# A change to a kernel

A Trainium2 kernel in raw Bass. Each change is traced through the code before it is run; then its result is given, and at the end why.

## The inputs

From the reference program:

~~~python
kernel_name = 'mk_rec_standalone_d1_rec_r8_fbc810'
_drawn_inputs = setup_inputs
def setup_inputs(seed: int=0):
    np.random.seed(seed)
    _w = jnp.asarray
    def _rec_inputs():
        import jax
        import jax.numpy as jnp
        _rk = jax.random.key(seed)
        r_target_key = -0.00154741 + 1.00114 * jax.random.normal(jax.random.fold_in(_rk, 1), (512, 64), jnp.float32)
        r_item_keys = -0.00010897 + 0.999902 * jax.random.normal(jax.random.fold_in(_rk, 2), (512, 200, 64), jnp.float32)
        r_item_values = 0.000157846 + 1.00013 * jax.random.normal(jax.random.fold_in(_rk, 3), (512, 200, 64), jnp.float32)
        r_mask = jax.random.randint(jax.random.fold_in(_rk, 4), (512, 200), 0, 2, jnp.int32)
        return (r_target_key, r_item_keys, r_item_values, r_mask)
    r_target_key, r_item_keys, r_item_values, r_mask = _rec_inputs()
    def _L0_rec_setup():
        import jax, jax.numpy as jnp
        import numpy as np
        B, L, D = (512, 200, 64)
        key = jax.random.key(seed)
        ks = jax.random.split(key, 7)
        target_key = jax.random.normal(ks[0], (B, D), dtype=jnp.float32)
        item_keys = jax.random.normal(ks[1], (B, L, D), dtype=jnp.float32)
        item_values = jax.random.normal(ks[2], (B, L, D), dtype=jnp.float32)
        mask = jax.random.randint(ks[3], (B, L), 0, 2, dtype=jnp.int32)
        scale = 1.0 / np.sqrt(D)
        W_target = jax.random.uniform(ks[4], (D, D), jnp.float32, -scale, scale)
        W_item = jax.random.uniform(ks[5], (D, D), jnp.float32, -scale, scale)
        W_value = jax.random.uniform(ks[6], (D, D), jnp.float32, -scale, scale)
        return {'target_key': target_key, 'item_keys': item_keys, 'item_values': item_values, 'mask': mask, 'W_target': W_target, 'W_item': W_item, 'W_value': W_value}
    _L0_rec_all = _L0_rec_setup()
    _L0_rec_in = {k: v for k, v in _L0_rec_all.items() if k in ('W_target', 'W_item', 'W_value')}
    del _L0_rec_all
    return {'r_target_key': r_target_key, 'r_item_keys': r_item_keys, 'r_item_values': r_item_values, 'r_mask': r_mask, 'L0_rec_W_target': _L0_rec_in['W_target'], 'L0_rec_W_item': _L0_rec_in['W_item'], 'L0_rec_W_value': _L0_rec_in['W_value']}
def setup_inputs(seed=0):
    import zlib
    import numpy as np
    out = dict(_drawn_inputs(seed))
    spreads = {}
    factors = {}
    for name, (base, spread) in spreads.items():
        noise = np.random.default_rng([zlib.crc32(name.encode()), seed]).standard_normal(out[name].shape)
        drawn = base * np.exp(spread * noise) if base else spread * noise
        out[name] = jnp.asarray(drawn.astype(out[name].dtype))
    for name, factor in factors.items():
        out[name] = (out[name] * factor).astype(out[name].dtype)
    return out
~~~

## The kernel

This version passes the check below.

~~~python
from contextlib import ExitStack
import concourse.bass as bass
from concourse import mybir
ALU = mybir.AluOpType
ACT = mybir.ActivationFunctionType
F32 = mybir.dt.float32
AX_X = mybir.AxisListType.X
P = 128
GRP = 4
GU = P // GRP
NT = 2
QUADS = GU // 4
QUADS_T = QUADS // NT
OCT = 8
OCTS = GU // OCT
OCTS_T = OCTS // NT
PAIRS_T = GU // 2 // NT
FULL = 128
HALF = 64
EIGHTH = 8
REPS = P // EIGHTH
PITCH_Q = GU + 4
PITCH_O = GU + OCT
PITCH_OH = GU + 2 * OCT
PITCH_P = GU + 2
LATE = GU // NT
MASKED = 1.0e8
ROUND = 16
def masked_attention_kernel(nc, first, keys, values_a, values_b, out):
    B, D = out.shape
    L = FULL + HALF + EIGHTH
    NBLK = B // P
    VB = 2 * D
    OB = OCT * D
    QB = 2 * L
    KCOLS = QUADS_T * GRP * QB
    W_TARGET = KCOLS
    W_ITEM = W_TARGET + D
    TARGETS = W_ITEM + D
    W_VALUE = TARGETS + B // 2
    MASK = W_VALUE + D
    FIRST = MASK + NBLK * L
    assert tuple(first.shape) == (P, FIRST)
    assert 2 * D == P and B == 4 * P
    A_HALF = OB
    A_FULL = A_HALF + GRP * OB
    A_COLS = A_FULL + OCTS_T * GRP * OB
    B_FULL = GRP * OB
    B_COLS = B_FULL + OCTS_T * GRP * OB
    CUTS = (0, 5, 7, PAIRS_T)
    out_blocks = out.rearrange("(n u) d -> n u d", u=P)
    with ExitStack() as ctx:
        def sb(name, shape, dt=F32):
            return ctx.enter_context(nc.sbuf_tensor(name, shape, dt))
        def psum(name, shape):
            return ctx.enter_context(nc.psum_tensor(name, shape, F32))
        def sem(name):
            return ctx.enter_context(nc.semaphore(name))
        key_room = sb("key_room", [P, KCOLS + FIRST])
        first_tile = key_room[:, KCOLS:]
        key_slot = (key_room[:, KCOLS:2 * KCOLS], key_room[:, 0:KCOLS])
        w_target = first_tile[:, W_TARGET:W_ITEM]
        w_item = first_tile[:, W_ITEM:TARGETS]
        targets = first_tile[:, TARGETS:W_VALUE]
        w_value_twice = first_tile[:, W_VALUE:MASK]
        mask = first_tile[:, MASK:FIRST].bitcast(mybir.dt.int32)
        value_a = sb("value_a", [P, A_COLS])
        value_b = sb("value_b", [P, B_COLS])
        w_both = sb("w_both", [P, 2 * D])
        mask_bias = sb("mask_bias", [P, NBLK, L])
        ident = sb("ident", [P, P])
        own_parity = sb("own_parity", [P, P // 2, 2])
        own_octet = sb("own_octet", [P, GRP, NT, OCTS_T, OCT])
        place_in_quad = sb("place_in_quad", [P, 4])
        in_pair = sb("in_pair", [P, 2])
        in_octet = sb("in_octet", [P, OCT])
        sta_query = sb("sta_query", [P, GRP, QUADS, PITCH_Q])
        sta_full = sb("sta_full", [P, GRP, OCTS, PITCH_O])
        sta_half = sb("sta_half", [P, GRP, NT, PITCH_OH])
        sta_eighth = sb("sta_eighth", [P, P])
        late_full = sb("late_full", [P, GRP, LATE + PAIRS_T * PITCH_P])
        second_biased = sb("second_biased", [P, L])
        biased = sb("biased", [P, L])
        neg_max = sb("neg_max", [P, 1])
        expd = sb("expd", [P, L])
        half_twice = sb("half_twice", [P, 2, HALF])
        eighth_again = sb("eighth_again", [P, REPS, EIGHTH])
        exp_sum = sb("exp_sum", [P, NBLK])
        inv_sum = sb("inv_sum", [P, NBLK])
        context_slots = sb("context_slots", [P, OCT, D])
        context = sb("context", [P, D])
        context_late = sb("context_late", [P, 2, D])
        context_t = sb("context_t", [P, P])
        result = sb("result", [P, NBLK, D])
        ps_query = [psum(f"ps_query{h}", [P, B // 2]) for h in range(2)]
        ps_scores = psum("ps_scores", [P, 512])
        ps_turn_full = psum("ps_turn_full", [P, 512])
        ps_turn_rest = psum("ps_turn_rest", [P, 512])
        ps_context = psum("ps_context", [P, 512])
        ps_late = psum("ps_late", [P, 512])
        ps_small = psum("ps_small", [P, 512])
        ps_full_t = ps_turn_full[:, 0:P]
        ps_half_t = ps_turn_rest[:, 0:P]
        ps_eighth_t = ps_turn_rest[:, P:2 * P]
        ps_w_both = ps_small[:, 256:256 + 2 * D]
        ps_context_t = ps_small[:, 0:P]
        ps_project = ps_small[:, P:P + D]
        s_key = [sem(f"s_key{s}") for s in range(NT)]
        s_value = [sem(f"s_value{s}") for s in range(NT)]
        s_value_piece = [sem(f"s_value_piece{c}") for c in range(len(CUTS))]
        s_key_used = sem("s_key_used")
        s_value_used = sem("s_value_used")
        s_fill = sem("s_fill")
        s_ident = sem("s_ident")
        s_parity = sem("s_parity")
        s_own = sem("s_own")
        s_places = sem("s_places")
        s_query_zero = sem("s_query_zero")
        s_full_zero = sem("s_full_zero")
        s_half_zero = sem("s_half_zero")
        s_late_zero = sem("s_late_zero")
        s_both = sem("s_both")
        s_both_copied = sem("s_both_copied")
        s_query = sem("s_query")
        s_sta_query = sem("s_sta_query")
        s_mask_bias = sem("s_mask_bias")
        s_second = sem("s_second")
        s_biased = sem("s_biased")
        s_neg_max = sem("s_neg_max")
        s_exp = sem("s_exp")
        s_half_twice = sem("s_half_twice")
        s_eighth_again = sem("s_eighth_again")
        s_inv_sum = sem("s_inv_sum")
        s_turn_full = sem("s_turn_full")
        s_turn_rest = sem("s_turn_rest")
        s_sta_full = sem("s_sta_full")
        s_sta_rest = sem("s_sta_rest")
        s_late_done = sem("s_late_done")
        s_late_full = sem("s_late_full")
        s_slots = sem("s_slots")
        s_context = sem("s_context")
        s_context_late = sem("s_context_late")
        s_context_t = sem("s_context_t")
        s_context_t_copied = sem("s_context_t_copied")
        s_project = sem("s_project")
        s_result = sem("s_result")
        s_stored = sem("s_stored")
        block = ctx.enter_context(nc.Block())
        @block.sync
        def _(sp):
            for n in range(NBLK):
                for s in range(NT):
                    if n > 0:
                        sp.wait_ge(s_key_used, NT * (n - 1) + s + 1)
                    if n == 0 and s == 0:
                        sp.dma_start(first_tile, first).then_inc(s_key[s], 16)
                    else:
                        sp.dma_start(key_slot[s], keys[n * NT + s - 1]).then_inc(s_key[s], 16)
                if n > 0:
                    sp.wait_ge(s_value_used, NT * (n - 1) + 1)
                sp.dma_start(value_a[:], values_a[n]).then_inc(s_value[0], 16)
                if n > 0:
                    sp.wait_ge(s_value_used, NT * n)
                if n < NBLK - 1:
                    sp.dma_start(value_b[:], values_b[n]).then_inc(s_value[1], 16)
                else:
                    begin = 0
                    for c, cut in enumerate(CUTS):
                        end = B_FULL + cut * GRP * VB
                        sp.dma_start(value_b[:, begin:end], values_b[n][:, begin:end]).then_inc(s_value_piece[c], 16)
                        begin = end
        @block.gpsimd
        def _(pool):
            nc.gpsimd.memset(ident[:], 0.0).then_inc(s_fill, 1)
            pool.wait_ge(s_fill, 1)
            nc.gpsimd.affine_select(out=ident[:], in_=ident[:], compare_op=ALU.not_equal, fill=1.0, base=0,
                                    pattern=[[-1, P]], channel_multiplier=1).then_inc(s_ident, 1)
            nc.gpsimd.memset(sta_full[:], 0.0).then_inc(s_full_zero, 1)
            nc.gpsimd.memset(sta_half[:], 0.0).then_inc(s_half_zero, 1)
            nc.gpsimd.memset(own_octet[:], 1.0).then_inc(s_fill, 1)
            pool.wait_ge(s_fill, 2)
            def keep_rows(tile, columns, first_row, done):
                base, pattern = first_row
                nc.gpsimd.affine_select(out=columns, in_=columns, compare_op=ALU.is_ge, fill=0.0, base=-base,
                                        pattern=[[-step, count] for step, count in pattern],
                                        channel_multiplier=1).then_inc(s_fill, 1)
                pool.wait_ge(s_fill, done)
                nc.gpsimd.affine_select(out=columns, in_=columns, compare_op=ALU.is_ge, fill=0.0,
                                        base=base + EIGHTH - 1, pattern=[[step, count] for step, count in pattern],
                                        channel_multiplier=-1).then_inc(s_own, 1)
            octet_rows = [[OCTS_T * EIGHTH, GRP], [EIGHTH, OCTS_T], [0, OCT]]
            keep_rows(own_octet, own_octet[:, :, 0], (0, octet_rows), 3)
            keep_rows(own_octet, own_octet[:, :, 1], (HALF, octet_rows), 4)
            nc.gpsimd.memset(late_full[:], 0.0).then_inc(s_late_zero, 1)
            for n in range(NBLK):
                pool.wait_ge(s_exp, ROUND * (n + 1))
                if n > 0:
                    pool.wait_ge(s_turn_rest, n)
                nc.gpsimd.tensor_copy(half_twice[:], expd[:, FULL:FULL + HALF].unsqueeze(1).to_broadcast([P, 2, HALF])) \
                    .then_inc(s_half_twice, ROUND)
        @block.scalar
        def _(act):
            act.wait_ge(s_both, 2)
            nc.scalar.mul(w_both[:], ps_w_both, float(D) ** -0.5).then_inc(s_both_copied, 1)
            def place_odd_queries(n):
                if n == 0:
                    act.wait_ge(s_query_zero, 1)
                    act.wait_ge(s_query, 1)
                else:
                    act.wait_ge(s_query, 1)
                    act.wait_ge(s_key_used, NT * n)
                users = ps_query[n // 2][D:P, n % 2 * P:(n % 2 + 1) * P].rearrange("p (g i b e) -> p g i b e", g=GRP, b=2, e=2)
                nc.scalar.copy(sta_query[D:P, :, :, 1:4:2], users[:, :, :, :, 1]).then_inc(s_sta_query, ROUND // 2)
            def exponentials(n):
                act.wait_ge(s_neg_max, n + 1)
                if n > 0:
                    act.wait_ge(s_turn_full, n)
                    act.wait_ge(s_half_twice, ROUND * n)
                    act.wait_ge(s_eighth_again, ROUND * n)
                nc.scalar.activation(expd[:], biased[:], ACT.Exp, bias=neg_max[:, 0:1], scale=1.0,
                                     accum_out=exp_sum[:, n:n + 1]).then_inc(s_exp, ROUND)
            def place_full(n):
                if n == 0:
                    act.wait_ge(s_full_zero, 1)
                act.wait_ge(s_turn_full, n + 1)
                nc.scalar.copy(sta_full[:, :, :, 0:OCT], ps_full_t.rearrange("p (g o x) -> p g o x", g=GRP, x=OCT)) \
                    .then_inc(s_sta_full, ROUND)
            def place_late_full():
                act.wait_ge(s_late_zero, 1)
                nc.scalar.copy(
                    late_full[:, :, LATE:].rearrange("p g (i c) -> p g i c", c=PITCH_P)[:, :, :, 0:2],
                    ps_full_t.rearrange("p (g s i e) -> p g s i e", g=GRP, s=NT, e=2)[:, :, 1]).then_inc(s_late_full, 1)
            def copy_context_t(n):
                act.wait_ge(s_context_t, n + 1)
                if n > 0:
                    act.wait_ge(s_project, n)
                nc.scalar.copy(context_t[0:D, :], ps_context_t[0:D, :]).then_inc(s_context_t_copied, ROUND)
            def finish(n):
                act.wait_ge(s_project, n + 1)
                act.wait_ge(s_inv_sum, n + 1)
                nc.scalar.activation(result[:, n, :], ps_project, ACT.Copy, scale=inv_sum[:, n:n + 1]) \
                    .then_inc(s_result, 1)
                act.wait_ge(s_result, n + 1)
                act.dma_start(out_blocks[n], result[:, n, :]).then_inc(s_stored, 16)
            place_odd_queries(0)
            for n in range(NBLK - 1):
                exponentials(n)
                place_full(n)
                place_odd_queries(n + 1)
                copy_context_t(n)
                finish(n)
            exponentials(NBLK - 1)
            place_full(NBLK - 1)
            place_late_full()
            finish(NBLK - 1)
            act.wait_ge(s_stored, 16 * NBLK)
        @block.vector
        def _(dve):
            nc.vector.memset(sta_query[:], 0.0).then_inc(s_query_zero, 1)
            for e in range(2):
                nc.vector.memset(own_parity[e * D:(e + 1) * D, :, e], 1.0).then_inc(s_parity, 1)
                nc.vector.memset(own_parity[e * D:(e + 1) * D, :, 1 - e], 0.0).then_inc(s_parity, 1)
            dve.wait_ge(s_ident, 1)
            nc.vector.tensor_reduce(place_in_quad[:], ident[:].rearrange("p (q c) -> p c q", c=4), AX_X, ALU.add) \
                .then_inc(s_places, 1)
            nc.vector.tensor_reduce(in_octet[:], ident[:].rearrange("p (o x) -> p x o", x=OCT), AX_X, ALU.add) \
                .then_inc(s_places, 1)
            dve.wait_ge(s_places, 2)
            nc.vector.tensor_reduce(in_pair[:], place_in_quad[:].rearrange("p (b e) -> p b e", e=2), AX_X, ALU.add) \
                .then_inc(s_places, 1)
            def place_even_queries(n):
                if n == 0:
                    dve.wait_ge(s_query_zero, 1)
                    dve.wait_ge(s_query, 1)
                else:
                    dve.wait_ge(s_query, 1)
                    dve.wait_ge(s_key_used, NT * n)
                users = ps_query[n // 2][0:D, n % 2 * P:(n % 2 + 1) * P].rearrange("p (g i b e) -> p g i b e", g=GRP, b=2, e=2)
                nc.vector.tensor_copy(sta_query[0:D, :, :, 0:4:2], users[:, :, :, :, 0]).then_inc(s_sta_query, ROUND // 2)
            def shift(n):
                dve.wait_ge(s_key_used, NT * (n + 1))
                if n == 0:
                    dve.wait_ge(s_mask_bias, 1)
                    dve.wait_ge(s_places, 3)
                else:
                    dve.wait_ge(s_exp, ROUND * n)
                nc.vector.scalar_tensor_tensor(second_biased[:], ps_scores[:, L:2 * L], in_pair[:, 1:2],
                                               mask_bias[:, n, :], ALU.mult, ALU.add).then_inc(s_second, 1)
                dve.wait_ge(s_second, n + 1)
                nc.vector.scalar_tensor_tensor(biased[:], ps_scores[:, 0:L], in_pair[:, 0:1],
                                               second_biased[:], ALU.mult, ALU.add).then_inc(s_biased, 1)
                dve.wait_ge(s_biased, n + 1)
                nc.vector.tensor_reduce(neg_max[:], biased[:], AX_X, ALU.max, negate=True).then_inc(s_neg_max, 1)
            def repeat_eighth(n):
                dve.wait_ge(s_exp, ROUND * (n + 1))
                if n > 0:
                    dve.wait_ge(s_turn_rest, n)
                nc.vector.tensor_copy(eighth_again[:],
                                      expd[:, FULL + HALF:L].unsqueeze(1).to_broadcast([P, REPS, EIGHTH])) \
                    .then_inc(s_eighth_again, ROUND)
            def place_rest(n):
                if n == 0:
                    dve.wait_ge(s_half_zero, 1)
                    dve.wait_ge(s_own, 2)
                dve.wait_ge(s_turn_rest, n + 1)
                halves = ps_half_t.rearrange("p (g s o x) -> p g s o x", g=GRP, s=NT, x=OCT)
                nc.vector.tensor_copy(sta_half[0:HALF, :, :, 0:OCT], halves[0:HALF, :, :, 0]) \
                    .then_inc(s_sta_rest, ROUND // 4)
                nc.vector.tensor_copy(sta_half[HALF:P, :, :, OCT:2 * OCT], halves[HALF:P, :, :, 1]) \
                    .then_inc(s_sta_rest, ROUND // 4)
                nc.vector.tensor_tensor(sta_eighth[:], ps_eighth_t, own_octet[:].rearrange("p g s o x -> p (g s o x)"),
                                        ALU.mult).then_inc(s_sta_rest, ROUND // 2)
            def invert_sum(n):
                dve.wait_ge(s_exp, ROUND * (n + 1))
                nc.vector.reciprocal(inv_sum[:, n:n + 1], exp_sum[:, n:n + 1]).then_inc(s_inv_sum, 1)
            def take_context(n):
                dve.wait_ge(s_value_used, NT * (n + 1))
                if n > 0:
                    dve.wait_ge(s_context, ROUND * n)
                    dve.wait_ge(s_context_t, n)
                nc.vector.tensor_tensor(context_slots[:], ps_context[:].rearrange("p (x d) -> p x d", x=OCT),
                                        in_octet[:].unsqueeze(2).to_broadcast([P, OCT, D]), ALU.mult) \
                    .then_inc(s_slots, 1)
                dve.wait_ge(s_slots, n + 1)
                nc.vector.tensor_reduce(context[:], context_slots[:].rearrange("p x d -> p d x"), AX_X, ALU.add) \
                    .then_inc(s_context, ROUND)
            def add_late():
                dve.wait_ge(s_context, ROUND * NBLK)
                dve.wait_ge(s_late_done, 1)
                nc.vector.tensor_tensor(context_late[:], ps_late[:, 0:VB].rearrange("p (e d) -> p e d", e=2),
                                        context[:].unsqueeze(1).to_broadcast([P, 2, D]), ALU.add) \
                    .then_inc(s_context_late, 1)
            def keep_own_late():
                dve.wait_ge(s_parity, 4)
                dve.wait_ge(s_project, NBLK - 1)
                dve.wait_ge(s_context_t, NBLK)
                nc.vector.tensor_tensor(context_t[:], ps_context_t, own_parity[:].rearrange("p i e -> p (i e)"),
                                        ALU.mult).then_inc(s_context_t_copied, ROUND)
            place_even_queries(0)
            dve.wait_ge(s_key[0], 16)
            nc.vector.tensor_scalar(mask_bias[:].rearrange("p n l -> p (n l)"), mask, -1.0, MASKED, ALU.add, ALU.mult).then_inc(s_mask_bias, 1)
            for n in range(NBLK):
                shift(n)
                repeat_eighth(n)
                place_rest(n)
                invert_sum(n)
                if n < NBLK - 1:
                    place_even_queries(n + 1)
                take_context(n)
            add_late()
            keep_own_late()
        @block.tensor
        def _(pe):
            pe.wait_ge(s_key[0], 16)
            for h in range(2):
                rows = slice(h * D, (h + 1) * D)
                nc.tensor.matmul(ps_w_both[rows, :], w_target[rows, :],
                                 w_item[rows, :].unsqueeze(1).to_broadcast([D, 2, D]),
                                 start=True, stop=True).then_inc(s_both, 1)
            pe.wait_ge(s_both_copied, 1)
            for h in range(2):
                rows = slice(h * D, (h + 1) * D)
                last = nc.tensor.matmul(ps_query[h][:], w_both[rows, :], targets[rows, :], start=True, stop=True)
            last.then_inc(s_query, 1)
            def window(sta, g, i):
                return sta[:, g].rearrange("p i c -> p (i c)")[:, i * GU:(i + 1) * GU]
            def score(done):
                for s in range(NT):
                    pe.wait_ge(s_key[s], done)
                    if s == 0:
                        pe.wait_ge(s_sta_query, done)
                    for k in range(QUADS_T):
                        for g in range(GRP):
                            c = (k * GRP + g) * QB
                            last = nc.tensor.matmul(
                                ps_scores[g * GU:(g + 1) * GU, 0:QB], window(sta_query, g, s * QUADS_T + k),
                                key_slot[s][:, c:c + QB], start=s == 0 and k == 0,
                                stop=s == NT - 1 and k == QUADS_T - 1)
                    last.then_inc(s_key_used, 1)
            def turn_weights(done):
                pe.wait_ge(s_exp, done)
                nc.tensor.transpose(ps_full_t, expd[:, 0:FULL], ident[:]).then_inc(s_turn_full, 1)
                pe.wait_ge(s_half_twice, done)
                nc.tensor.transpose(ps_half_t, half_twice[:].rearrange("p r l -> p (r l)"), ident[:])
                pe.wait_ge(s_eighth_again, done)
                nc.tensor.transpose(ps_eighth_t, eighth_again[:].rearrange("p r l -> p (r l)"), ident[:]) \
                    .then_inc(s_turn_rest, 1)
            def weigh_a(done):
                pe.wait_ge(s_value[0], done)
                pe.wait_ge(s_sta_full, done)
                for k in range(OCTS_T):
                    for g in range(GRP):
                        c = A_FULL + (k * GRP + g) * OB
                        nc.tensor.matmul(ps_context[g * GU:(g + 1) * GU, :], window(sta_full, g, k),
                                         value_a[:, c:c + OB], start=k == 0, stop=False)
                pe.wait_ge(s_sta_rest, done)
                nc.tensor.matmul(ps_context[:], sta_eighth[:], value_a[:, 0:OB], start=False, stop=False)
                for g in range(GRP):
                    c = A_HALF + g * OB
                    last = nc.tensor.matmul(ps_context[g * GU:(g + 1) * GU, :], window(sta_half, g, 0),
                                            value_a[:, c:c + OB], start=False, stop=False)
                last.then_inc(s_value_used, 1)
            def weigh_b(done):
                pe.wait_ge(s_value[1], done)
                for g in range(GRP):
                    c = g * OB
                    nc.tensor.matmul(ps_context[g * GU:(g + 1) * GU, :], window(sta_half, g, 1),
                                     value_b[:, c:c + OB], start=False, stop=False)
                for k in range(OCTS_T):
                    for g in range(GRP):
                        c = B_FULL + (k * GRP + g) * OB
                        last = nc.tensor.matmul(ps_context[g * GU:(g + 1) * GU, :], window(sta_full, g, OCTS_T + k),
                                                value_b[:, c:c + OB], start=False, stop=k == OCTS_T - 1)
                last.then_inc(s_value_used, 1)
            def turn_context(done):
                pe.wait_ge(s_ident, 1)
                pe.wait_ge(s_context, done)
                nc.tensor.transpose(ps_context_t[0:D, :], context[:], ident[:]).then_inc(s_context_t, 1)
            def project(done, rows):
                pe.wait_ge(s_context_t_copied, done)
                nc.tensor.matmul(ps_project, context_t[0:rows, :], w_value_twice[0:rows, :], start=True, stop=True) \
                    .then_inc(s_project, 1)
            def weigh_late():
                pe.wait_ge(s_value_piece[0], 16)
                for g in range(GRP):
                    c = g * OB
                    last = nc.tensor.matmul(ps_context[g * GU:(g + 1) * GU, :], window(sta_half, g, 1),
                                            value_b[:, c:c + OB], start=False, stop=True)
                last.then_inc(s_value_used, 1)
                pe.wait_ge(s_late_full, 1)
                for k in range(PAIRS_T):
                    if k in CUTS:
                        pe.wait_ge(s_value_piece[CUTS.index(k) + 1], 16)
                    for g in range(GRP):
                        c = B_FULL + (k * GRP + g) * VB
                        last = nc.tensor.matmul(ps_late[g * GU:(g + 1) * GU, 0:VB], late_full[:, g, k * GU:(k + 1) * GU],
                                                value_b[:, c:c + VB], start=k == 0, stop=k == PAIRS_T - 1)
                last.then_inc(s_late_done, 1)
            def turn_context_late():
                pe.wait_ge(s_context_late, 1)
                nc.tensor.transpose(ps_context_t, context_late[:].rearrange("p e d -> p (e d)"), ident[:]) \
                    .then_inc(s_context_t, 1)
            with nc.Fori(ROUND, ROUND * (NBLK + 1), ROUND, engines=[mybir.EngineType.PE]) as done:
                score(done)
                turn_weights(done)
                weigh_a(done)
                with pe.If(done < ROUND * NBLK):
                    weigh_b(done)
                    turn_context(done)
                    project(done, D)
            weigh_late()
            turn_context_late()
            project(ROUND * NBLK, P)
def kernel(**inputs):
    import numpy as np
    import concourse.bacc as bacc
    from concourse.bass_utils import run_bass_kernel_spmd
    target, mask = np.asarray(inputs["r_target_key"]), np.asarray(inputs["r_mask"])
    B, L = mask.shape
    D = target.shape[1]
    NBLK = B // P
    tiles = NBLK * NT
    k = np.asarray(inputs["r_item_keys"]).reshape(NBLK, GRP, NT, QUADS_T, 2, 2, L, D)
    k = k.transpose(0, 2, 5, 7, 3, 1, 4, 6).reshape(tiles, P, QUADS_T * GRP * 2 * L)
    v = np.asarray(inputs["r_item_values"]).reshape(NBLK, GRP, NT, OCTS_T, OCT, L, D)
    full = v[..., 0:FULL, :].transpose(0, 2, 5, 3, 1, 4, 6).reshape(NBLK, NT, FULL, OCTS_T * GRP * OCT * D)
    half = v[..., FULL:FULL + HALF, :].transpose(0, 2, 3, 5, 1, 4, 6).reshape(NBLK, NT, P, GRP * OCT * D)
    eighth = v[..., FULL + HALF:L, :].transpose(0, 2, 1, 3, 5, 4, 6).reshape(NBLK, NT, HALF, OCT * D)
    late = v[NBLK - 1, :, 1].reshape(GRP, PAIRS_T, 2, L, D)
    late_full = late[..., 0:FULL, :].transpose(3, 1, 0, 2, 4).reshape(FULL, PAIRS_T * GRP * 2 * D)
    eighth = eighth.reshape(NBLK, P, OCT * D)
    full_b = full[:, 1].copy()
    full_b[NBLK - 1] = late_full
    values_b = np.concatenate([half[:, 1], full_b], axis=2)
    halves = np.split(np.asarray(target).T, 2, axis=1)
    small = np.concatenate([
        np.concatenate([inputs["L0_rec_W_target"], inputs["L0_rec_W_item"], half_targets,
                        np.asarray(inputs["L0_rec_W_value"]).T], axis=1) for half_targets in halves], axis=0)
    mask_rows = np.ascontiguousarray(mask.reshape(NBLK, P, L).transpose(1, 0, 2).reshape(P, NBLK * L))
    small = np.concatenate([small, mask_rows.view(np.float32)], axis=1)
    arrays = {
        "first": np.concatenate([k[0], small], axis=1),
        "keys": k[1:],
        "values_a": np.concatenate([eighth, half[:, 0], full[:, 0]], axis=2),
        "values_b": values_b,
    }
    arrays = {name: np.ascontiguousarray(a) for name, a in arrays.items()}
    nc = bacc.Bacc("TRN2", target_bir_lowering=False, num_devices=1)
    args = [nc.dram_tensor(name, a.shape, mybir.dt.from_np(a.dtype), kind="ExternalInput").ap()
            for name, a in arrays.items()]
    out = nc.dram_tensor("out", target.shape, F32, kind="ExternalOutput").ap()
    masked_attention_kernel(nc, *args, out)
    r = run_bass_kernel_spmd(nc, [arrays], core_ids=[0])
    return r.results[0]["out"]
~~~

## The check

Each version is built for the chip and then run in the instruction-level simulator with its race detector on. The run must end, and the outputs must be finite and agree with the reference within bounds. A version can fail by a data race, a semaphore race, a deadlock, NaN or inf, wrong values, a read of memory that it has not written, or a refusal by the build. The simulator fills memory that was never written with NaN and refuses most reads of bytes that still belong to an earlier tile.

## Change 1, to the kernel above

~~~diff
--- before.py
+++ after.py
@@ -369,13 +369,13 @@
                     pe.wait_ge(s_key[s], done)
                     if s == 0:
                         pe.wait_ge(s_sta_query, done)
-                    for k in range(QUADS_T):
+                    with nc.Fori(0, QUADS_T, 1, engines=[mybir.EngineType.PE]) as k:
                         for g in range(GRP):
-                            c = (k * GRP + g) * QB
                             last = nc.tensor.matmul(
-                                ps_scores[g * GU:(g + 1) * GU, 0:QB], window(sta_query, g, s * QUADS_T + k),
-                                key_slot[s][:, c:c + QB], start=s == 0 and k == 0,
-                                stop=s == NT - 1 and k == QUADS_T - 1)
+                                ps_scores[g * GU:(g + 1) * GU, 0:QB],
+                                sta_query[:, g].rearrange("p i c -> p (i c)")[:, bass.ds(k * GU + s * QUADS_T * GU, GU)],
+                                key_slot[s][:, bass.ds(k * (GRP * QB) + g * QB, QB)], start=s == 0,
+                                stop=s == NT - 1)
                     last.then_inc(s_key_used, 1)
             def turn_weights(done):
                 pe.wait_ge(s_exp, done)
~~~

### Trace

1. One hunk, inside `score(done)` on PE. The Python loop over k becomes a runtime `nc.Fori(0, QUADS_T, 1)` nested in the outer `Fori`. The `sta_query` window and the `key_slot[s]` columns become `bass.ds` slices on k. `start` becomes `s == 0` and `stop` becomes `s == NT - 1`. `last.then_inc(s_key_used, 1)` stays outside the inner loop. Touched: `ps_scores`, `sta_query`, `key_slot`, `s_key_used`.

2. Indices. GU = 32, QUADS = 8, QUADS_T = 4, QB = 400, KCOLS = 4*4*400 = 6400. Old window start: (s*4 + k)*32. New: k*32 + s*128. For s=0,k=0 both give 0; for s=0,k=3 both give 96; for s=1,k=3 both give 224, ending at 256 within 8*36 = 288. Key columns: old (k*4+g)*400, new k*1600 + g*400; k=3,g=3 starts at 6000 and ends at 6400. The addresses agree in every trip.

3. Operand legality. Both slices move only along the free dimension, partitions still start at 0, and float32 offsets are whole elements. The output is 400 fp32 columns, inside the 512 of one bank. The outer loop already runs a PE register loop with an `If` inside. Nothing printed shows the nested form being refused.

4. Do the flags keep the sum? With s=0, each of k=0..3 now issues `start=True` on the same quadrant of `ps_scores`. As the Trainium skill's page on PSUM states, a first-matmul flag clears the written bits over the bank and written quadrants, and the product overwrites. Window i has nonzero columns only for its own four users (pitch 36 against a stride of 32 puts the quad at columns 4i..4i+3). After k=0, rows 0..3 of a group hold scores; k=1 overwrites those rows with zeros. After k=3 only rows 12..15 survive from s=0. The s=1 trips then add rows 16..31 correctly. Rows 0..11 of each group end with score zero, so 48 users per block get a softmax over the mask alone. On a chip that is finite and wrong.

5. How often does the increment fire? `last` names the g=3 matmul emitted once in the inner loop's body. `then_inc(s_key_used, 1)` attaches to that instruction, even though the Python line comes after the `with`. The instruction executes on k=0,1,2,3, so each s adds 4 rather than 1. Block 0 takes `s_key_used` to 4 after s=0 and 8 after s=1, where the waits expect 1 and 2.

6. Consumer SP, n=1, s=0: `sp.wait_ge(s_key_used, NT * (n - 1) + s + 1)` waits for 1. Before it SP only issues the block 0 DMAs, with no wait. The value 1 arrives after k=0 of s=0. SP then issues `dma_start(key_slot[0], keys[1])`, writing `key_room[:, KCOLS:2*KCOLS]`. PE still has to read columns 1600..6399 of that same slot for k=1,2,3. Is there another wait that orders them? PE's waits here were `s_key[0]` >= 16 and the one on `s_sta_query`, both met before the loop. Nothing orders the DMA after those reads, so this is a race on SBUF bytes.

7. Consumer SP, s=1: the wait for 2 is met by k=1 of s=0. The DMA for `keys[2]` then targets `key_slot[1]`, which PE has not started to read for block 0, and may also overlap the still pending `keys[0]` DMA into that slot on the same `s_key[1]`. In that case a wait for 16 could be met by a mixture of increments from the two, a secondary semaphore hazard.

8. Consumer DVE: `shift(0)` waits for `s_key_used` >= 2, also met after k=1 of s=0, then reads `ps_scores[:, L:2 * L]` while PE keeps writing the same bank. That is a second unordered pair, and a bank conflict. The even and odd query placements for block 1 wait for 2 as well, but sit behind later waits; by the time they run the exponentials have been taken, possibly from early scores.

9. Hang? All waits on `s_key_used` are lower bounds and the count only runs ahead, so none starves.

10. Ranking. The overwritten sums in step 4 are certain on a chip. The missing ordering in steps 6 and 8 exists on every schedule and arises in the first block's first scoring pass. The semaphore mixing in step 7 needs the k=1 increment, one trip after the k=0 increment that releases the write into `key_slot[0]`. The forecast is a data race, on `key_slot[0]` or `ps_scores`, with wrong values behind it.

Verdict before the run: it fails with a data race (chance of passing: 2 in 100).

### Result

The version was refused by the build.

~~~text
AssertionError: a register-held lhsT / LDWEIGHTS address is not supported with float32 operands
  line 492, in kernel: masked_attention_kernel(nc, *args, out)
  line 352, in masked_attention_kernel: @block.tensor
  line 444, in _: score(done)
  line 374, in score: last = nc.tensor.matmul(
~~~

## Why change 1 failed

Another version passed the same check. Against the failing version (the hunks that bear on the fault; 9 others are left out):

~~~diff
--- before.py
+++ after.py
@@ -369,13 +388,13 @@
                     pe.wait_ge(s_key[s], done)
                     if s == 0:
                         pe.wait_ge(s_sta_query, done)
-                    with nc.Fori(0, QUADS_T, 1, engines=[mybir.EngineType.PE]) as k:
+                    for k in range(QUADS_T):
                         for g in range(GRP):
+                            c = (k * GRP + g) * QB
                             last = nc.tensor.matmul(
-                                ps_scores[g * GU:(g + 1) * GU, 0:QB],
-                                sta_query[:, g].rearrange("p i c -> p (i c)")[:, bass.ds(k * GU + s * QUADS_T * GU, GU)],
-                                key_slot[s][:, bass.ds(k * (GRP * QB) + g * QB, QB)], start=s == 0,
-                                stop=s == NT - 1)
+                                ps_scores[g * GU:(g + 1) * GU, 0:QB], window(sta_query, g, s * QUADS_T + k),
+                                key_slot[s][:, c:c + QB], start=s == 0 and k == 0,
+                                stop=s == NT - 1 and k == QUADS_T - 1)
                     last.then_inc(s_key_used, 1)
             def turn_weights(done):
                 pe.wait_ge(s_exp, done)
~~~

The diff replaced the Python `for k in range(QUADS_T)` with `nc.Fori(0, QUADS_T, 1, ...)`, so k became a register value. The stationary operand became `sta_query[:, g].rearrange("p i c -> p (i c)")[:, bass.ds(k * GU + s * QUADS_T * GU, GU)]`, whose start is known only at run time. `sta_query` comes from `sb(...)`, which defaults to `F32`. The builder refuses exactly that pairing: "a register-held lhsT / LDWEIGHTS address is not supported with float32 operands". It stops at the `nc.tensor.matmul` in `score`. The rule comes from the message; no Trainium skill page states it. The message names only the lhsT, so whether the register-held `key_slot[s]` slice would be accepted is not run.

The passing version restores `for k in range(QUADS_T)` and `window(sta_query, g, s * QUADS_T + k)`, whose offsets are build-time integers from 0 to 224. That removes the cause. The kernel at the top, which passes the check, has the outer `nc.Fori` over `done`, which shows that a PE register loop by itself is accepted: in it `done` feeds waits and conditions, never a matmul address.

On a chip. The build refuses this version, so no program exists and nothing reaches a chip.

The trace in hindsight. Step 3 went wrong. It recognised "a PE register loop" around the matmul and closed with "Nothing printed shows the nested form being refused". That tested the loop's form, and took the register-held stationary address as legal because its offsets were whole elements on the free dimension. The printed code showed the difference: the passing kernel's `done` reaches only `wait_ge` and `pe.If`, and every lhsT has a fixed offset, while `sb` makes `sta_query` float32. The new operand was therefore a form the kernel had never used, and its risk should have stayed open.

Steps 1 and 2 hold. Steps 4 to 9 describe what a built program would do, and none of it was run. Recounted, step 4 holds for a chip: `start=s == 0` on each of four trips leaves rows 12..15 from s=0, losing 12 rows in each of 4 groups, 48 users. Step 5's four increments per s is likely. The passing version has neither fault, since its start is `s == 0 and k == 0` and its increment follows an unrolled loop. Step 10 ranked run-time faults and left out a build refusal, so its forecast of a data race was false.

To carry over. When a Python loop around a matmul becomes a register loop, check whether the loop value now enters the lhsT address and whether the operands are float32, because the builder refuses that combination before any race or flag error can appear.
